# A change to a kernel

A Trainium2 kernel in Tile. Each change is traced through the code before it is run; then its result is given, and at the end why.

## The inputs

The reference program's inputs, by name, type and shape:

~~~text
x: float32 [4, 256, 256]
ctx_2048: float32 [4, 1601, 256]
pos_BxS2: int32 [4, 1601]
itok_BxS_4096_4607: int32 [4, 256]
mask_BxS2_bk0: bool [4, 1601]
L0_attn_qn_g: float32 [256]
L0_attn_qn_b: float32 [256]
L0_attn_kvn_g: float32 [256]
L0_attn_kvn_b: float32 [256]
L0_attn_Wq: float32 [256, 256]
L0_attn_bq: float32 [256]
L0_attn_Wkv: float32 [256, 512]
L0_attn_bkv: float32 [512]
L0_attn_Wo: float32 [256, 256]
L0_attn_bo: float32 [256]
L0_attn_ln_g: float32 [16]
L0_attn_ln_b: float32 [16]
L0_ffn_w_fc: float32 [1024, 256]
L0_ffn_w_proj: float32 [256, 1024]
L1_attn_norm_scale: float32 [256]
L1_attn_conv_w: float32 [256, 1, 4]
L1_attn_conv_b: float32 [256]
L1_attn_in_proj_w: float32 [768, 256]
L1_attn_dt_bias: float32 [256]
L1_attn_head_mix: float32 [16, 16]
L1_attn_out_proj_w: float32 [256, 256]
L1_xattn_Wq: float32 [2048, 256]
L1_xattn_Wk: float32 [512, 256]
L1_xattn_Wv: float32 [512, 256]
L1_xattn_Wo: float32 [256, 2048]
L1_xattn_q_norm_w: float32 [128]
L1_xattn_k_norm_w: float32 [128]
L1_ffn_w_gate: float32 [256, 8]
L1_ffn_wi_0: float32 [8, 256, 128]
L1_ffn_wi_1: float32 [8, 256, 128]
L1_ffn_wo: float32 [8, 128, 256]
~~~

## The kernel

This version passes the check below. Parts that the changes do not touch are left out, as marked.

~~~python
import math
from contextlib import ExitStack
import numpy as np
import concourse.bass as bass
import concourse.tile as tile
from concourse import mybir
from concourse._compat import with_exitstack
F32 = mybir.dt.float32
I32 = mybir.dt.int32
U8 = mybir.dt.uint8
BF16 = mybir.dt.bfloat16
AF = mybir.ActivationFunctionType
ALU = mybir.AluOpType
AX = mybir.AxisListType
PSUM = bass.MemoryType.PSUM
P = 128
B, S, D = 4, 256, 256
S2 = 1601
S2P = 1664
NC2 = 13
NKEY = S + S2
NCH = 15
NS = 12
H0, HD0 = 16, 16
NKV, REP, HD1 = 4, 4, 128
FF = 1024
NA = 3
NDB = 3
LAG = 6
NE, ME = 8, 128
NEG = -1.0e30
SCALE1 = float(np.float32(1.0) / np.sqrt(HD1).astype(np.float32))
QCLIP = 128.0 - 1e-6
PI_LO = 3.1415925
ROUND = 12582912.0
TWO_PI = (6.28125, 1.9340515e-3, 1.2556275e-6)
def _constants():
    f = np.float32
    p = np.arange(P)
    c = {}
    c["ident"] = np.eye(P, dtype=f)
    c["ones"] = np.ones((P, P), f)
    c["tri"] = np.where(p[None, :] <= p[:, None], 0.0, NEG).astype(f)
    c["hmask"] = (p[:, None] // HD0 == np.arange(8)[None, :]).astype(f)
    def interleaved(ang):
        cos, sin = np.cos(ang.astype(np.float64)), np.sin(ang.astype(np.float64))
        return np.repeat(cos, 2, 1), np.stack([-sin, sin], -1).reshape(len(ang), -1)
    def halves(ang):
        cos, sin = np.cos(ang.astype(np.float64)), np.sin(ang.astype(np.float64))
        return np.concatenate([cos, cos], 1), np.concatenate([-sin, sin], 1)
    t = np.arange(S, dtype=f)[:, None]
    freq0 = (np.arange(0, HD0, 2, dtype=f) / f(HD0)) * np.log(f(30000.0))
    freq1 = f(1.0) / f(10000.0) ** (np.arange(0, 16, 2, dtype=f) / f(16))
    for n, (cc, ss) in (("r0", interleaved(t * freq0[None])), ("r1", halves(t * freq1[None]))):
        for m, a in (("c", cc), ("s", ss)):
            c[n + m] = a.astype(f).reshape(2, P, 16).transpose(1, 0, 2).reshape(P, 32)
    freq2 = 1.0 / 10000.0 ** (np.arange(0, HD1, 2) / HD1)
    c["invf"] = np.broadcast_to(freq2.astype(f)[None], (P, 64))
    ch = p // 32
    same = ch[:, None] == ch[None, :]
    c["cum"] = (same & (p[:, None] <= p[None, :])).astype(f)
    c["first"] = (same & (p[:, None] % 32 == 0)).astype(f)
    last = p % 32 == 31
    k8 = np.arange(8)
    selc = [(last[:, None] & (4 * j + ch[:, None] <= k8[None])) for j in range(2)]
    sell = [(last[:, None] & (4 * j + ch[:, None] == k8[None])) for j in range(2)]
    c["selcum"] = np.stack(selc, 1).astype(f).reshape(P, 16)
    c["sellast"] = np.stack(sell, 1).astype(f).reshape(P, 16)
    c["selstab"] = np.broadcast_to((p == 31)[:, None], (P, 8)).astype(f)
    sx = np.zeros((P, 8), f)
    sx[:8] = k8[:, None] < k8[None]
    c["strict8"] = sx
    ex = np.zeros((P, 2, P), f)
    for j in range(2):
        ex[:8, j] = k8[:, None] == 4 * j + ch[None]
    c["expand"] = ex.reshape(P, 2 * P)
    c["dmask"] = (p[:, None] % 16 == np.arange(16)[None]).astype(f)
    c["iota8"] = np.broadcast_to((k8 - 8.0)[None], (P, 8)).astype(f)
    at, off = {}, 0
    for n, a in c.items():
        at[n] = (off, a.shape[1])
        off += a.shape[1]
    return np.ascontiguousarray(np.concatenate(list(c.values()), 1), dtype=f), at
_COLS = ("qg", "qb", "kg", "kb", "ns", "cb", "w0", "w1", "w2", "w3")
_ROWS = {"bqkv": (0, 768), "bo": (768, 256), "dtb": (1024, 256), "qnw": (1280, 128), "knw": (1408, 128)}
NROW = 1536
@with_exitstack
def decoder_kernel(ctx: ExitStack, tc: tile.TileContext, at, t, out):
    nc = tc.nc
    V, A, G, T = nc.vector, nc.scalar, nc.gpsimd, nc.tensor
    const = ctx.enter_context(tc.tile_pool(name="const", bufs=1))
    small = ctx.enter_context(tc.tile_pool(name="small", bufs=2))
    wk = ctx.enter_context(tc.tile_pool(name="wk", bufs=1))
    front = ExitStack()
    fr = front.enter_context(tc.tile_pool(name="fr", bufs=1))
    psum_of = ExitStack()
    ps = psum_of.enter_context(tc.tile_pool(name="ps", bufs=1, space=PSUM))
    ones = [4]
    count = [0]
    def uid():
        count[0] += 1
        return count[0]
    def p1(name):
        return ps.tile([P, 512], F32, tag="one", name=name, bufs=ones[0])
    def p2(name):
        return ps.tile([P, 1024], F32, tag="two", name=name, bufs=2)
    def fa(b, name, dt=F32):
        return fr.tile([P, 512], dt, tag=f"a{b}", name=name, bufs=NA)
    def fb(b, name):
        return fr.tile([P, 1024], F32, tag=f"b{b}", name=name, bufs=4)
    def db(name):
        return wk.tile([P, 1024], F32, tag="db", name=name, bufs=NDB)
    def sm(shape, tag, name, bufs=2, dt=F32):
        return small.tile(shape, dt, tag=tag, name=name, bufs=bufs)
    xs = []
    for b in range(B):
        xb = const.tile([P, 2, D], F32, tag=f"x{b}", name=f"x{b}")
        nc.sync.dma_start(out=xb, in_=t["x"][b].rearrange("(j p) d -> p j d", p=P))
        xs.append(xb)
    n_const = t["consts"].shape[1]
    cst = const.tile([P, n_const], F32, tag="cst", name="cst")
    nc.sync.dma_start(out=cst, in_=t["consts"])
    def cc(name):
        o, n = at[name]
        return cst[:, o : o + n]
    ident = cc("ident")
    cols = const.tile([P, 22], F32, tag="cols", name="cols")
    nc.sync.dma_start(out=cols, in_=t["cols"])
    def col(name, c):
        k = 2 * _COLS.index(name) + c
        return cols[:, k : k + 1]
    lng, lnb = cols[:, 20:21], cols[:, 21:22]
    qln = const.tile([P, 2], F32, tag="qln", name="qln")
    V.tensor_scalar(qln, cols[:, 20:22], 1.0 / math.sqrt(HD0), None, ALU.mult)
    nhalf = const.tile([P, 4], F32, tag="nhalf", name="nhalf")
    V.memset(nhalf, -0.5)
    hpi = const.tile([P, 1], F32, tag="hpi", name="hpi")
    V.memset(hpi, math.pi / 2)
    def row(r, name):
        o, n = _ROWS[name]
        nc.scalar.dma_start(out=r[:, 0:n], in_=t["rows"][:, o : o + n].to_broadcast([P, n]))
        return r[:, 0:n]
    qnw, knw = (row(const.tile([P, HD1], F32, tag=n, name=n), n) for n in ("qnw", "knw"))
    def weight(w, name, k0, k1, n0, n1, eng=None):
        c, n = (k1 - k0) // P, n1 - n0
        w = w[:, 0 : c * n].rearrange("p (c n) -> p c n", c=c)
        (eng or nc.sync).dma_start(out=w, in_=t[name][k0:k1, n0:n1].rearrange("(c p) n -> p c n", p=P))
        return w
    def moments(xb, nm):
        mv = sm([P, 2, 2], "mv", f"mv_{nm}")
        for j in range(2):
            st = sm([P, 6], "bnst", f"st_{nm}{j}")
            V.bn_stats(st, xb[:, j, :])
            V.bn_aggr(mv[:, j, :], st)
        return mv
    def rsqrt(v, eps, nm, n=2):
        e = sm([P, n], f"rse{n}", f"rse_{nm}")
        V.tensor_scalar(e, v, eps, 1e-30, ALU.add, ALU.max)
        r = sm([P, n], f"rsr{n}", f"rsr_{nm}")
        G.tensor_tensor(r, e, nhalf[:, :n], ALU.pow)
        return r
    def newton(v, nm, n):
        r = sm([P, n], f"nr{n}", f"nr_{nm}")
        ri = r.bitcast(I32)
        V.tensor_scalar(ri, v.bitcast(I32), 1, None, ALU.logical_shift_right)
        V.tensor_scalar(ri, ri, -1.0, float(0x5F3759DF), ALU.mult, ALU.add)
        q = sm([P, n], f"nq{n}", f"nq_{nm}")
        for _ in range(3):
            V.tensor_mul(q, r, r)
            V.scalar_tensor_tensor(q, v, -0.5, q, ALU.mult, ALU.mult)
            V.scalar_tensor_tensor(r, q, 1.5, r, ALU.add, ALU.mult)
        return r
    def twice_normed(mv, eps2, nm):
        arg = sm([P, 4], "arg", f"arg_{nm}")
        V.tensor_scalar(arg[:, 0:2], mv[:, :, 1], 1.0 + eps2, 1e-5 * eps2, ALU.mult, ALU.add)
        V.tensor_scalar(arg[:, 2:4], mv[:, :, 1], 1e-5, None, ALU.add)
        return rsqrt(arg, 0.0, nm, n=4)
    def centred(xh, xb, mv, r):
        xh = xh.rearrange("p (j d) -> p j d", j=2)
        nm = sm([P, 2], "nmr", f"nmr{uid()}", 4)
        V.scalar_tensor_tensor(nm, mv[:, :, 0], -1.0, r[:, 0:2], ALU.mult, ALU.mult)
        for j in range(2):
            A.activation(xh[:, j, :], xb[:, j, :], AF.Identity, bias=nm[:, j : j + 1], scale=r[:, j : j + 1])
        return xh
    def to_features(xh, nm):
        tp = p1(f"tp_{nm}")
        for c in range(2):
            for j in range(2):
                T.transpose(tp[:, c * 256 + j * P : c * 256 + (j + 1) * P], xh[:, j, c * P : (c + 1) * P], ident)
        return tp
    def fw(name, k, n0, n1, eng):
        w = fr.tile([P, (k // P) * (n1 - n0)], F32, tag=f"{name}{n0}", name=f"{name}{n0}")
        return weight(w, name, 0, k, n0, n1, eng)
    wqkv = fw("wqkv", D, 0, 768, nc.sync)
    bqkv, bo, dtb = (row(fr.tile([P, _ROWS[n][1]], F32, tag=n, name=n), n) for n in ("bqkv", "bo", "dtb"))
    wo0 = fw("wo0", D, 0, D, nc.sync)
    wfc = fw("wfc", D, 0, FF, nc.scalar)
    wpj = fw("wpj", FF, 0, D, nc.scalar)
    win = fw("win", D, 0, 768, nc.scalar)
    wout = fw("wout", D, 0, D, nc.scalar)
    identb = fr.tile([P, P], BF16, tag="identb", name="identb")
    G.tensor_copy(identb, ident)
    trib = fr.tile([P, 2, P], BF16, tag="trib", name="trib")
    G.memset(trib[:, 0, :], 0.0)
    G.tensor_copy(trib[:, 1, :], cc("tri"))
    gam = []
    kron = fr.tile([P, 2, 256], F32, tag="kron", name="kron")
    def shared_weights():
        for w in (wfc, wpj):
            nm = f"g{len(gam)}"
            w2 = w.rearrange("p c n -> p (c n)")
            part = sm([P, 1], "gpart", f"part{nm}")
            V.tensor_reduce(part, w2, AX.X, ALU.add, apply_absolute_value=True)
            pg = p1(f"pg{nm}")
            T.matmul(pg[:, 0:1], lhsT=cc("ones"), rhs=part, start=True, stop=True)
            gw = fr.tile([P, 1], F32, tag=nm, name=nm)
            V.tensor_scalar(gw, pg[:, 0:1], 1.0 / (FF * D), None, ALU.mult)
            hi = sm([P, 1], "ghi", f"hi{nm}")
            V.tensor_scalar(hi, gw, 1e-6, 0.5, ALU.add, ALU.mult)
            lo = sm([P, 1], "glo", f"lo{nm}")
            V.tensor_scalar(lo, hi, -1.0, None, ALU.mult)
            gam.append(gw)
            yield
            for i in range(2):
                wi = w2[:, i * 1024 : (i + 1) * 1024]
                neg = db(f"neg{nm}{i}")
                V.tensor_scalar(neg, wi, lo, None, ALU.is_lt)
                V.scalar_tensor_tensor(wi, wi, hi, neg, ALU.is_gt, ALU.subtract)
                yield
        hmr = fr.tile([P, 2, 16], F32, tag="hmr", name="hmr")
        nc.scalar.dma_start(out=hmr, in_=t["hmrep"])
        for c in range(2):
            V.tensor_mul(
                kron[:, c, :].rearrange("p (m d) -> p m d", d=16), hmr[:, c, :, None].to_broadcast([P, 16, 16]),
                cc("dmask")[:, None, :].to_broadcast([P, 16, 16]),
            )
        yield
    def self_attention(b):
# ... lines 239 to 245 left out
        yield
        xh = centred(fa(b, f"xh{b}"), xb, mv, rr)
        nrm = sm([P, 2], "nrm", f"nrm{b}")
        V.scalar_tensor_tensor(nrm, var, math.sqrt(D) * HD0 ** -0.25, rr[:, 2:4], ALU.mult, ALU.mult)
        n2 = sm([P, 2], "n2", f"n2{b}")
        V.tensor_mul(n2, nrm, nrm)
        V.tensor_scalar(n2, n2, 1.0 / HD0, None, ALU.mult)
        G.tensor_tensor(xb, xb, bo[:, None, :].to_broadcast([P, 2, D]), ALU.add)
        yield
        tp = to_features(xh, f"sa{b}")
        xx = fb(b, f"xqkv{b}").rearrange("p (e c t) -> p e c t", e=2, c=2)
        for c in range(2):
            V.tensor_scalar(xx[:, 0, c, :], tp[:, c * 256 : c * 256 + 256], col("qg", c), col("qb", c), ALU.mult, ALU.add)
        for c in range(2):
            A.activation(xx[:, 1, c, :], tp[:, c * 256 : c * 256 + 256], AF.Identity, bias=col("kb", c), scale=col("kg", c))
        yield
        qk = fb(b, f"qk{b}").rearrange("p (j n) -> p j n", j=2)
        for j in range(2):
            js = slice(j * P, (j + 1) * P)
            pq = p1(f"pq{b}{j}")
            for e in range(2):
                for c in range(2):
                    T.matmul(
                        pq[:, e * 256 : e * 256 + 256], lhsT=xx[:, e, c, js], rhs=wqkv[:, c, e * 256 : e * 256 + 256],
                        start=c == 0, stop=c == 1,
                    )
            V.tensor_add(qk[:, j, :], pq, bqkv[:, 0:512])
            yield
        v = fa(b, f"v{b}").rearrange("p (j d) -> p j d", j=2)
        pv = p1(f"pv{b}")
        for j in range(2):
            for c in range(2):
                T.matmul(
                    pv[:, j * 256 : j * 256 + 256], lhsT=xx[:, 1, c, j * P : (j + 1) * P], rhs=wqkv[:, c, 512:768],
                    start=c == 0, stop=c == 1,
                )
        V.tensor_add(v, pv.rearrange("p (j d) -> p j d", j=2), bqkv[:, None, 512:768].to_broadcast([P, 2, D]))
        hd = [P, 2, 32, HD0]
        q4 = qk.rearrange("p j (h d) -> p j h d", d=HD0)
        t1 = fb(b, f"t1{b}")
        t14 = t1.rearrange("p (j h d) -> p j h d", j=2, d=HD0)
        t2 = fb(b, f"t2{b}")
        rc = cc("r0c").rearrange("p (j d) -> p j d", j=2)
        rs = cc("r0s").rearrange("p (j d two) -> p j d two", j=2, two=2)
        for j in range(2):
            V.tensor_mul(t14[:, j], q4[:, j], rc[:, j, None, :].to_broadcast([P, 32, HD0]))
            q5 = qk[:, j, :].rearrange("p (h d two) -> p h d two", d=8, two=2)
            t25 = t2[:, j * 512 : j * 512 + 512].rearrange("p (h d two) -> p h d two", d=8, two=2)
            for e in range(2):
                G.tensor_tensor(t25[:, :, :, e], q5[:, :, :, 1 - e], rs[:, j, None, :, e].to_broadcast([P, 32, 8]), ALU.mult)
        yield
        V.tensor_add(t1, t1, t2)
        t13 = t1.rearrange("p (h d) -> p h d", d=HD0)
        mean = sm([P, 64], "hmean", f"hm{b}")
        V.tensor_reduce(mean, t13, AX.X, ALU.add)
        V.tensor_scalar(mean, mean, 1.0 / HD0, None, ALU.mult)
        V.tensor_sub(t13, t13, mean[:, :, None].to_broadcast([P, 64, HD0]))
        yield
        A.activation(t2, t1, AF.Square)
        ss = sm([P, 2, 32], "hss", f"hss{b}")
        V.tensor_reduce(ss, t2.rearrange("p (j h d) -> p j h d", j=2, d=HD0), AX.X, ALU.add)
        for j in range(2):
            V.tensor_scalar(ss[:, j, :], ss[:, j, :], n2[:, j : j + 1], 1e-5, ALU.mult, ALU.add)
        fac = newton(ss.rearrange("p j h -> p (j h)"), f"hf{b}", 64).rearrange("p (j h) -> p j h", j=2)
        for j in range(2):
            V.tensor_scalar(fac[:, j, :], fac[:, j, :], nrm[:, j : j + 1], None, ALU.mult)
        yield
        V.tensor_mul(t14, t14, fac[:, :, :, None].to_broadcast(hd))
        qkn = t1.rearrange("p (j n) -> p j n", j=2)
        yield
        tq = to_features(qkn[:, :, 0:256], f"q{b}")
        qT = fa(b, f"qT{b}")
        V.tensor_scalar(qT, tq, qln[:, 0:1], qln[:, 1:2], ALU.mult, ALU.add)
        tk = to_features(qkn[:, :, 256:512], f"k{b}")
        kT = fa(b, f"kT{b}")
        A.activation(kT, tk, AF.Identity, bias=lnb, scale=lng)
        kT = kT.rearrange("p (c t) -> p c t", c=2)
        qT = qT.rearrange("p (c t) -> p c t", c=2)
        a = fb(b, f"a{b}")[:, 0:512].rearrange("p (j d) -> p j d", j=2)
        yield
        for g in range(4):
            c, h0 = g // 2, 4 * (g % 2)
            qm = fb(b, f"qm{b}{g}").rearrange("p (h t) -> p h t", h=4)
            G.tensor_tensor(
                qm, qT[:, c, None, :].to_broadcast([P, 4, S]), cc("hmask")[:, h0 : h0 + 4, None].to_broadcast([P, 4, S]), ALU.mult
            )
            yield
            for j in range(2):
                js = slice(j * P, (j + 1) * P)
                nk = P * (j + 1)
                sc = p2(f"sc{b}{j}{g}")
                s3 = sc[:, 0 : 4 * nk].rearrange("p (h k) -> p h k", h=4)
                per = 512 // nk
                for i in range(0, 4, per):
                    mask = trib[:, None, 1 - j : 2, :].to_broadcast([P, per, j + 1, P]).rearrange("p h i k -> p h (i k)")
                    T.matmul(s3[:, i : i + per, :], lhsT=identb, rhs=mask, start=True, stop=False)
                    for hh in range(i, i + per):
                        T.matmul(
                            s3[:, hh, :], lhsT=qm[:, hh, js], rhs=kT[:, c, 0:nk], start=False, stop=hh == i + per - 1,
                        )
                mx = sm([P, 4], "mx4", f"mx{b}{j}{g}", 4)
                V.tensor_reduce(mx, s3, AX.X, ALU.max, negate=True)
                yield
                e = fb(b, f"sm{b}{j}{g}").rearrange("p (h k) -> p h k", h=4)
                sums = sm([P, 4], "sums", f"sum{b}{j}{g}", 4)
                for hh in range(4):
                    A.activation(
                        e[:, hh, 0:nk], s3[:, hh, :], AF.Exp, bias=mx[:, hh : hh + 1],
                        accum_out=sums[:, hh : hh + 1],
                    )
                V.reciprocal(sums, sums)
                yield
                pT = fb(b, f"pT{b}{j}{g}").rearrange("p (k n) -> p k n", k=2)
                for kc in range(j + 1):
                    tp = p1(f"tpp{b}{j}{g}{kc}")
                    for hh in range(4):
                        T.transpose(tp[:, hh * P : (hh + 1) * P], e[:, hh, kc * P : (kc + 1) * P], ident)
                    A.copy(pT[:, kc, :], tp)
                yield
                po = p1(f"po{b}{j}{g}")
                for hh in range(4):
                    hs = slice((4 * g + hh) * 16, (4 * g + hh + 1) * 16)
                    for kc in range(j + 1):
                        T.matmul(
                            po[:, hh * 16 : hh * 16 + 16], lhsT=pT[:, kc, hh * P : (hh + 1) * P], rhs=v[:, kc, hs],
                            start=kc == 0, stop=kc == j,
                        )
                V.tensor_mul(
                    a[:, j, g * 64 : g * 64 + 64].rearrange("p (h d) -> p h d", d=16),
                    po[:, 0:64].rearrange("p (h d) -> p h d", d=16), sums[:, :, None].to_broadcast([P, 4, 16]),
                )
                yield
        ta = to_features(a, f"a{b}")
        aT = fb(b, f"aT{b}")[:, 0:512].rearrange("p (c t) -> p c t", c=2)
        A.copy(aT.rearrange("p c t -> p (c t)"), ta)
        yield
        pw = p1(f"pw{b}")
        for j in range(2):
            for c in range(2):
                T.matmul(
                    pw[:, j * 256 : j * 256 + 256], lhsT=aT[:, c, j * P : (j + 1) * P], rhs=wo0[:, c, :], start=c == 0, stop=c == 1
                )
        xf = xb.rearrange("p j d -> p (j d)")
        V.tensor_add(xf, xf, pw)
        yield
    def memory_attention(b):
        xb = xs[b]
        last = S2 - 12 * P
        mk = sm([NC2, P], "mk", f"mk{b}", 1, U8)
        V.memset(mk, 0.0)
        nc.sync.dma_start(out=mk[0:12, :], in_=t["mask"][b, 0 : 12 * P].rearrange("(c p) -> c p", p=P))
        nc.sync.dma_start(out=mk[12:13, 0:last], in_=t["mask"][b : b + 1, 12 * P : S2])
        mf = sm([NC2, P], "mf", f"mf{b}", 1)
        V.tensor_scalar(mf, mk, -1.0, -NEG, ALU.add, ALU.mult)
        cnt = sm([NC2, 1], "cnt", f"cnt{b}", 1)
        V.tensor_reduce(cnt, mk, AX.X, ALU.max)
        pm = p1(f"xpm{b}")
        T.transpose(pm[:, 0:NC2], mf, ident[0:NC2, 0:NC2])
        T.matmul(pm[:, 64:65], lhsT=cc("ones")[0:NC2, :], rhs=cnt, start=True, stop=True)
        mb = sm([P, NC2], "mb", f"mb{b}")
        V.tensor_copy(mb, pm[:, 0:NC2])
# ... lines 407 to 410 left out
        yield
        xh = centred(fa(b, f"xxh{b}"), xb, mv, r1)
        tp = to_features(xh, f"xa{b}")
        hT = fa(b, f"hT{b}")
        A.copy(hT, tp)
        hT = hT.rearrange("p (c t) -> p c t", c=2)
        yield
        ss = []
        for i in range(4):
            n = 4 if i < 3 else 1
            r = P if i < 3 else last
            w = 512 if i < 3 else last
            cT = db(f"xcT{b}{i}")[:, 0 : 2 * w].rearrange("p (c n) -> p c n", c=2)
            nc.sync.dma_start(out=cT, in_=t["ctxT"][b][:, i * 512 : i * 512 + w].rearrange("(c p) n -> p c n", p=P))
            sc = p2(f"xsc{b}{i}").rearrange("p (k q) -> p k q", k=4)
            for k in range(n):
                for c in range(2):
                    T.matmul(sc[0:r, k, :], lhsT=cT[:, c, k * P : k * P + r], rhs=hT[:, c, :], start=c == 0, stop=c == 1)
            s = fb(b, f"xs{b}{i}").rearrange("p (k q) -> p k q", k=4) if i < 3 else fa(b, f"xs{b}{i}")[:, None, 0:S]
            for k in range(n):
                A.activation(s[0:r, k, :], sc[0:r, k, :], AF.Identity, bias=mb[0:r, 4 * i + k : 4 * i + k + 1])
            ss.append(s)
            yield
        acc = fb(b, f"xacc{b}").rearrange("p (k q) -> p k q", k=4)
        V.tensor_tensor(acc, ss[0], ss[1], ALU.max)
        V.tensor_tensor(acc, acc, ss[2], ALU.max)
        V.tensor_tensor(acc[0:last, 0, :], acc[0:last, 0, :], ss[3][0:last, 0, :], ALU.max)
        V.tensor_tensor(acc[:, 0:2, :], acc[:, 0:2, :], acc[:, 2:4, :], ALU.max)
        V.tensor_tensor(acc[:, 0, :], acc[:, 0, :], acc[:, 1, :], ALU.max)
# ... lines 440 to 462 left out
        po = p1(f"xpo{b}")
# ... lines 464 to 487 left out
    def quantised(xn, nm):
        g = sm([P, 1], "qg", f"qg{nm}")
        V.tensor_reduce(g, xn, AX.X, ALU.max, apply_absolute_value=True)
        V.tensor_scalar(g, g, QCLIP / 128.0, None, ALU.mult)
        ng = sm([P, 1], "qng", f"qng{nm}")
        V.tensor_scalar(ng, g, -1.0, None, ALU.mult)
        V.tensor_scalar(xn, xn, g, ng, ALU.min, ALU.max)
# ... lines 495 to 503 left out
        tp = to_features(xh, f"ff{b}")
# ... lines 505 to 508 left out
        hs = []
# ... lines 510 to 563 left out
        tp = to_features(xh, f"ss{b}")
# ... lines 565 to 593 left out
        A.activation(gate, pgt, AF.Tanh, scale=0.5)
# ... lines 595 to 599 left out
        pf = p2(f"pf{b}").rearrange("p (j n) -> p j n", j=2)
# ... lines 601 to 616 left out
        A.activation(dt, dt, AF.Ln, bias=1.0)
# ... lines 618 to 622 left out
        T.matmul(pc, lhsT=cc("cum"), rhs=dtf, start=True, stop=True)
# ... lines 624 to 627 left out
        T.matmul(p0, lhsT=cc("first"), rhs=dtf, start=True, stop=True)
        e, ls = el[:, 0:512], el[:, 512:1024]
        V.tensor_add(ls, lg, p0)
        A.activation(e, ls, AF.Exp, scale=-1.0)
# ... lines 632 to 634 left out
        T.matmul(pu, lhsT=cc("cum"), rhs=e, start=True, stop=True)
# ... lines 636 to 655 left out
        A.activation(en, ncd, AF.Exp, scale=-1.0)
# ... lines 657 to 692 left out
    def ea(name):
        return s5["wb"].tile([P, 512], F32, tag="ea", name=name, bufs=4)
    def experts(b):
        xb = xs[b]
        wgt = sm([P, 2, NE], "wgt", f"wgt{b}", 1)
# ... lines 698 to 706 left out
        tp = to_features(xh, f"mo{b}")
# ... lines 708 to 737 left out
        V.tensor_scalar(w1, w2, 1.0, None, ALU.add)
        V.reciprocal(w1, w1)
        V.tensor_scalar(w1, w1, 0.5, None, ALU.mult)
        V.tensor_mul(w2, w2, w1)
        gts = sm(s8, "gts", f"gts{b}", 1)
        V.tensor_mul(gts, hots[0], w1[:, :, None].to_broadcast(s8))
        V.tensor_mul(hots[1], hots[1], w2[:, :, None].to_broadcast(s8))
        V.tensor_add(gts, gts, hots[1])
        yield
        for e2 in range(0, NE, 2):
            wi = db(f"wi{b}{e2}").rearrange("p (i c n) -> p i c n", i=2, c=2)
            for i, name in enumerate(("wi0", "wi1")):
                nc.sync.dma_start(
                    out=wi[:, i], in_=t[name][:, e2 * ME : (e2 + 2) * ME].rearrange("(c p) n -> p c n", p=P)
                )
            we = weight(s5["wb"].tile([P, 512], F32, tag="we", name=f"we{b}{e2}", bufs=2), "woe", e2 * ME, (e2 + 2) * ME, 0, D)
            for f in range(2):
# ... lines 755 to 762 left out
                it = ea(f"it{b}{e}")[:, 0:256]
                A.activation(it, ph[:, 0:256], AF.Tanh, scale=0.5)
                V.scalar_tensor_tensor(it, it, 1.0, ph[:, 0:256], ALU.add, ALU.mult)
                V.tensor_mul(it, it, ph[:, 256:512])
                yield
                pe = p1(f"mpe{b}{e}")
                for j in range(2):
                    T.matmul(pe[:, j * 256 : j * 256 + 256], lhsT=it[:, j * P : (j + 1) * P], rhs=we[:, f, :], start=True, stop=True)
                for j in range(2):
                    V.scalar_tensor_tensor(
                        xb[:, j, :], pe[:, j * 256 : j * 256 + 256], gts[:, j, e : e + 1], xb[:, j, :], ALU.mult, ALU.add
                    )
                yield
        nc.sync.dma_start(out=out[b].rearrange("(j p) d -> p j d", p=P), in_=xb)
        yield
    def before(b):
        for stage in (self_attention, memory_attention, feed_forward, recurrence):
            yield from stage(b)
    s5 = {}
    def s_tile(name):
        return s5["wb"].tile([P, 2, 512], F32, tag="s", name=name, bufs=NS)
    def run(gen):
        for _ in gen:
            pass
    bt = {}
    gt = {}
    NPAIR = 8
    LAST = NKEY - 14 * P
    def angles(b):
        d = bt.setdefault(b, {})
        pi = wk.tile([P, NCH], I32, tag="pi", name=f"pi{b}")
        nc.sync.dma_start(out=pi, in_=t["pos"][b])
        pf = wk.tile([P, NCH], F32, tag="pf", name=f"pf{b}")
        V.tensor_copy(pf, pi)
        sh = [P, NCH, 64]
        ang, sn = (
            (s5["wb"].tile([P, 960], F32, tag=n, name=f"{n}{b}") if s5 else fb(B - 1, f"{n}{b}"))[:, 0 : NCH * 64].rearrange(
                "p (a b) -> p a b", a=NCH
            )
            for n in ("ang", "sn")
        )
        V.tensor_mul(ang, pf[:, :, None].to_broadcast(sh), cc("invf")[:, None, :].to_broadcast(sh))
        yield
        V.tensor_scalar(sn, ang, 1.0 / (2 * math.pi), ROUND, ALU.mult, ALU.add)
        yield
        V.tensor_scalar(sn, sn, ROUND, None, ALU.subtract)
        yield
        for c in TWO_PI:
            V.scalar_tensor_tensor(ang, sn, -c, ang, ALU.mult, ALU.add)
            yield
        V.tensor_scalar(ang, ang, PI_LO, -PI_LO, ALU.min, ALU.max)
        yield
        A.activation(sn, ang, AF.Sin)
        A.activation(ang, ang, AF.Abs)
        A.activation(ang, ang, AF.Sin, bias=hpi, scale=-1.0)
        d["angles"] = (ang, sn)
        yield
    def tables(b, only="kq"):
        d = bt[b]
        ang, sn = d["angles"]
        for nm, n, w in (("k", NCH, knw), ("q", 2, qnw)):
            if nm not in only:
                continue
            tb = [P, n, 64]
            ctab = wk.tile([P, n, HD1], F32, tag=f"c{nm}", name=f"ctab{nm}{b}")
            stab = wk.tile([P, n, HD1], F32, tag=f"s{nm}", name=f"stab{nm}{b}")
            wlo, whi = w[:, None, 0:64].to_broadcast(tb), w[:, None, 64:128].to_broadcast(tb)
            d[nm] = (ctab, stab)
            V.tensor_mul(ctab[:, :, 0:64], ang[:, 0:n, :], wlo)
# ... lines 832 to 836 left out
    def normed_tokens(b):
        mv = moments(xs[b], f"xb{b}")
        r1 = rsqrt(mv[:, :, 1], 1e-5, f"xb{b}")
        bt[b]["centred"] = lambda: centred(s5["wb"].tile([P, 512], F32, tag="xh", name=f"bxh{b}"), xs[b], mv, r1)
    def token_features(b):
        tp = to_features(bt[b]["xh"], f"xb{b}")
        yT = s5["wb"].tile([P, 2, S], F32, tag="yT", name=f"yTb{b}")
        A.copy(yT.rearrange("p c t -> p (c t)"), tp)
        bt[b]["yT"] = yT
    def rope_tiles(nm):
        place, deep = (s5["wb"], 4) if s5 else (fr, 1)
        sq = place.tile([P, 4, HD1], F32, tag="sqr", name=f"sq{nm}")
        r = place.tile([P, 4, HD1], F32, tag="rope", name=f"rope{nm}", bufs=deep)
        u = place.tile([P, 4, HD1], F32, tag="ropu", name=f"ropu{nm}", bufs=min(deep, 2))
        return sq, r, u
    def rotate(src, ctab, stab, sq, r, u):
        A.activation(sq, src, AF.Square)
        V.tensor_mul(r, src, ctab)
        V.tensor_mul(u[:, :, 0:64], src[:, :, 64:128], stab[:, :, 0:64])
        V.tensor_mul(u[:, :, 64:128], src[:, :, 0:64], stab[:, :, 64:128])
    def factor(sq, r, u, n, nm, mean, eps, rn):
        G.tensor_tensor(r[:, 0:n, :], r[:, 0:n, :], u[:, 0:n, :], ALU.add)
        ss = sm([P, 4], "ss4", f"ss{nm}", 4)
        V.tensor_reduce(ss[:, 0:n], sq[:, 0:n, :], AX.X, ALU.add)
        V.tensor_scalar(ss[:, 0:n], ss[:, 0:n], mean, eps, ALU.mult, ALU.add)
        G.tensor_tensor(rn, ss[:, 0:n], nhalf[:, 0:n], ALU.pow)
    def normed(r, rn, n):
        for q in range(n):
            A.activation(r[:, q, :], r[:, q, :], AF.Copy, scale=rn[:, q : q + 1])
    def tiles(b, g):
        if (b, g) not in gt:
            gt[b, g] = {
                "kT": (s5["wb"] if g % 2 else wk).tile([P, NKEY], F32, tag="kT", name=f"kTb{b}{g}"),
                "v": (s5["wb"] if g % 2 else wk).tile([P, NCH, HD1], F32, tag="v", name=f"vb{b}{g}"),
                "kn": sm([P, NCH], f"kn{g % 2}", f"kn{b}{g}", 1),
                "wkv": weight(
                    wk.tile([P, 512], F32, tag="wkv", name=f"wkv{b}{g}", bufs=2), "wkv1", 0, D, g * 256, (g + 1) * 256
                ),
            }
        return gt[b, g]
    def prep_q(b, g, j):
        d, e = bt[b], tiles(b, g)
        if j == 0:
            e["wq"] = weight(
                s5["wb"].tile([P, 1024], F32, tag="wq", name=f"wq{b}{g}", bufs=2), "wq1", 0, D, g * 512, (g + 1) * 512
            )
            e["qT"] = s5["wb"].tile([P, 4, S], F32, tag="qT", name=f"qTb{b}{g}", bufs=2)
        nm = f"q{b}{g}{j}"
# ... lines 885 to 895 left out
        tp = p1(f"tp{nm}")
# ... lines 897 to 899 left out
    def load_wo(b, g):
        w = s5["wb"].tile([P, 1024], F32, tag="wo", name=f"wo{b}{g}", bufs=2)
        gt[b, g]["wo"] = weight(w, "wo1", g * 512, (g + 1) * 512, 0, D)
    def prep_kv(b, g, i):
        d, e = bt[b], tiles(b, g)
        nm = f"k{b}{g}{i}"
# ... lines 906 to 925 left out
        tp = p1(f"tp{nm}")
# ... lines 927 to 960 left out
    class Pair:
        def __init__(self, b, g, h):
            self.b, self.g, self.h, self.nm = b, g, h, f"{b}{g}{h}"
            self.s = []
            self.rows = [P] * (NPAIR - 1) + [LAST]
            self.wide = [2] * (NPAIR - 1) + [1]
        def score(self, c):
# ... lines 968 to 972 left out
            if c == 0:
                self.acc = s5["wb"].tile([P, 512], F32, tag="acc", name=f"acc{self.nm}")
# ... lines 975 to 983 left out
        def maximum(self):
            nm, acc = self.nm, self.acc
            tm = p1(f"tm{nm}")
            for i in range(4):
                T.transpose(tm[:, i * P : (i + 1) * P], acc[:, i * P : (i + 1) * P], ident)
            mq = sm([P, 4], "mq", f"mq{nm}")
            V.tensor_reduce(mq, tm.rearrange("p (i k) -> p i k", i=4), AX.X, ALU.max)
            yield
            self.bc = ps.tile([P, 512], F32, tag="bc", name=f"bc{nm}")
            for i in range(4):
                T.transpose(self.bc[:, i * P : (i + 1) * P], mq[:, i : i + 1].to_broadcast([P, P]), ident)
        def exponential(self, c):
            n, w, s = self.rows[c], self.wide[c], self.s[c]
            V.tensor_tensor(
                s[0:n, 0:w, :], s[0:n, 0:w, :], self.bc[0:n, None, :].to_broadcast([n, w, 512]), ALU.subtract
            )
            A.activation(s[0:n, 0:w, :], s[0:n, 0:w, :], AF.Exp)
            if c == 1:
                self.sum = s5["wb"].tile([P, 2, 512], F32, tag="sum", name=f"sum{self.nm}")
                G.tensor_tensor(self.sum, self.s[0], s, ALU.add)
            elif c > 1:
                G.tensor_tensor(self.sum[0:n, 0:w, :], self.sum[0:n, 0:w, :], s[0:n, 0:w, :], ALU.add)
        def weigh(self, c):
            e = gt[self.b, self.g]
            if c == 0:
                self.po = ps.tile([P, 512], F32, tag="po", name=f"bpo{self.nm}")
            n = self.rows[c]
            for i in range(self.wide[c]):
                k = 2 * c + i
                T.matmul(self.po, lhsT=e["v"][0:n, k, :], rhs=self.s[c][0:n, i, :], start=k == 0, stop=k == NCH - 1)
        def finish(self):
            b, g, nm = self.b, self.g, self.nm
            e, su = gt[b, g], self.sum
            G.tensor_tensor(su[:, 0, :], su[:, 0, :], su[:, 1, :], ALU.add)
            aT = s5["wb"].tile([P, 512], F32, tag="aT", name=f"aT{nm}", bufs=3)
            e[self.h] = aT
            A.copy(aT, self.po)
            yield
            ts = p1(f"ts{nm}")
            for i in range(4):
                T.transpose(ts[:, i * P : (i + 1) * P], su[:, 0, i * P : (i + 1) * P], ident)
            rs = sm([P, 4], "rs", f"rs{nm}")
            V.tensor_reduce(rs, ts.rearrange("p (i k) -> p i k", i=4), AX.X, ALU.add)
            V.reciprocal(rs, rs)
            yield
            rb = p1(f"rb{nm}")
            for i in range(4):
                T.transpose(rb[:, i * P : (i + 1) * P], rs[:, i : i + 1].to_broadcast([P, P]), ident)
            V.tensor_mul(aT, aT, rb)
            yield
# ... lines 1034 to 1039 left out
                            pw[:, j * 256 : j * 256 + 256], lhsT=e[h - h % 2][:, o : o + P], rhs=e["wo"][:, h, :],
                            start=h == 0, stop=h == 3,
                        )
                xf = xs[b].rearrange("p j d -> p (j d)")
                V.tensor_add(xf, xf, pw)
    side = before_head(0, 0)
    said = None
    tern = shared_weights()
    gens = [before(b) for b in range(B)]
    alive, tick = B, 0
    while alive:
        alive = 0
        for b, gen in enumerate(gens):
            if tick < LAG * b or next(gen, run) is not run:
                alive += 1
        if tick > 2:
            next(tern, None)
        if tick > 24 and tick % 4 == 0 and said != "context":
            said = next(side)
        tick += 1
    front.close()
    psum_of.close()
    s5["wb"] = ctx.enter_context(tc.tile_pool(name="wb", bufs=1))
    ps = ctx.enter_context(tc.tile_pool(name="ps5", bufs=1, space=PSUM))
    ones[0] = 6
    run(side)
    heads = [(b, g) for b in range(B) for g in range(NKV)]
    pairs = [Pair(b, g, h) for b, g in heads for h in (0, 2)]
    QA, KA, HB, HC = (3, 7), (11, 13, 15, 17), 3, 6
    DE, DW = 10, 11
    places, taken = {}, set()
    STEPS = NPAIR * len(pairs) + DW + 5
    def put(place, gen, last=False, bank=False):
        while bank and place in taken:
            place += 1
        if bank:
            taken.add(place)
        places.setdefault(place, []).append((gen, last))
        return place
    def loader(b, g):
        load_wo(b, g)
        yield
    def tokens(b):
        normed_tokens(b)
        yield
        bt[b]["xh"] = bt[b]["centred"]()
        yield
        token_features(b)
        yield
    for n, pair in enumerate(pairs):
        e = NPAIR * n + NPAIR - 1
        gen = pair.maximum()
        put(2 * e + 3, gen, bank=True)
        put(2 * e + 4, gen, True)
        e += DW
        gen = pair.finish()
        put(2 * e + 1, gen)
        put(2 * e + 4, gen, bank=True)
        put(2 * e + 7, gen, pair.h == 0, bank=True)
        if pair.h:
            put(2 * e + 10, gen, True, bank=True)
    for k, (b, g) in enumerate(heads):
        base = 32 * (k - 1)
        if k:
            if g == 0:
# ... lines 1105 to 1107 left out
                gen = tokens(b)
                for i, o in enumerate((-8, -6, -3)):
                    put(base + o, gen, i == 2, i == 2)
                for o, n in ((-5, "q"), (-3, "q"), (7, "k"), (11, "k")):
                    gen = tables(b, n) if o in (-5, 7) else gen
                    put(base + o, gen, o in (-3, 11))
            for f, when in ((prep_q, QA), (prep_kv, KA)):
                for i, o in enumerate(when):
                    gen = f(b, g, i)
                    spot = put(base + 2 * o, gen, bank=f is prep_q)
# ... lines 1118 to 1127 left out
    def others(place):
        for gen, last in places.pop(place, ()):
            if last:
                run(gen)
            else:
                next(gen)
# ... lines 1134 to 1147 left out
def kernel(**inputs):
# ... lines 1149 to 1151 left out
    consts, at = _constants()
# ... lines 1153 to 1158 left out
    def two(a):
        return a.reshape(2, P).T
    conv = i["L1_attn_conv_w"].reshape(D, 4)
    cols = [
        two(i["L0_attn_qn_g"]), two(i["L0_attn_qn_b"]), two(i["L0_attn_kvn_g"]), two(i["L0_attn_kvn_b"]),
        two(i["L1_attn_norm_scale"]), two(i["L1_attn_conv_b"]), *(two(conv[:, k]) for k in range(4)),
        np.tile(i["L0_attn_ln_g"], 8)[:, None], np.tile(i["L0_attn_ln_b"], 8)[:, None],
# ... lines 1166 to 1197 left out
    for name, a in arrays.items():
        a = np.ascontiguousarray(a)
        feed[f"in_{name}"] = a
        aps[name] = nc.dram_tensor(f"in_{name}", a.shape, mybir.dt.from_np(a.dtype), kind="ExternalInput").ap()
    out = nc.dram_tensor("out", (B, S, D), F32, kind="ExternalOutput").ap()
# ... lines 1203 to 1207 left out
~~~

## The check

Each version is built for the chip and then run in the instruction-level simulator with its race detector on. The run must end, and the outputs must be finite and agree with the reference within bounds. A version can fail by a data race, a semaphore race, a deadlock, NaN or inf, wrong values, a read of memory that it has not written, or a refusal by the build. The simulator fills memory that was never written with NaN and refuses most reads of bytes that still belong to an earlier tile. Tile gives a tile its slot at its first write; tiles of one tag take their slots in the order in which the code first writes them, while other ready work may be reordered; a deadlock over slots is found when the kernel is built.

## Change 1, to the kernel above

~~~diff
--- before.py
+++ after.py
@@ -41,7 +41,7 @@
     c["ident"] = np.eye(P, dtype=f)
     c["ones"] = np.ones((P, P), f)
     c["tri"] = np.where(p[None, :] <= p[:, None], 0.0, NEG).astype(f)
-    c["hmask"] = (p[:, None] // HD0 == np.arange(8)[None, :]).astype(f)
+    c["par"] = (p[:, None] // HD0 % 2 == np.arange(2)[None, :]).astype(f)
     def interleaved(ang):
         cos, sin = np.cos(ang.astype(np.float64)), np.sin(ang.astype(np.float64))
         return np.repeat(cos, 2, 1), np.stack([-sin, sin], -1).reshape(len(ang), -1)
@@ -130,8 +130,9 @@
         k = 2 * _COLS.index(name) + c
         return cols[:, k : k + 1]
     lng, lnb = cols[:, 20:21], cols[:, 21:22]
-    qln = const.tile([P, 2], F32, tag="qln", name="qln")
-    V.tensor_scalar(qln, cols[:, 20:22], 1.0 / math.sqrt(HD0), None, ALU.mult)
+    qln = const.tile([P, 2, 2], F32, tag="qln", name="qln")
+    for e in range(2):
+        V.tensor_scalar(qln[:, e, :], cols[:, 20:22], 1.0 / math.sqrt(HD0), cc("par")[:, e : e + 1], ALU.mult, ALU.mult)
     nhalf = const.tile([P, 4], F32, tag="nhalf", name="nhalf")
     V.memset(nhalf, -0.5)
     hpi = const.tile([P, 1], F32, tag="hpi", name="hpi")
@@ -200,9 +201,8 @@
     wout = fw("wout", D, 0, D, nc.scalar)
     identb = fr.tile([P, P], BF16, tag="identb", name="identb")
     G.tensor_copy(identb, ident)
-    trib = fr.tile([P, 2, P], BF16, tag="trib", name="trib")
-    G.memset(trib[:, 0, :], 0.0)
-    G.tensor_copy(trib[:, 1, :], cc("tri"))
+    trib = fr.tile([P, P], BF16, tag="trib", name="trib")
+    G.tensor_copy(trib, cc("tri"))
     gam = []
     kron = fr.tile([P, 2, 256], F32, tag="kron", name="kron")
     def shared_weights():
@@ -314,66 +314,86 @@
         qkn = t1.rearrange("p (j n) -> p j n", j=2)
         yield
         tq = to_features(qkn[:, :, 0:256], f"q{b}")
-        qT = fa(b, f"qT{b}")
-        V.tensor_scalar(qT, tq, qln[:, 0:1], qln[:, 1:2], ALU.mult, ALU.add)
+        qm = fb(b, f"qm{b}").rearrange("p (e n) -> p e n", e=2)
+        V.tensor_scalar(qm[:, 0, :], tq, qln[:, 0, 0:1], qln[:, 0, 1:2], ALU.mult, ALU.add)
+        A.activation(qm[:, 1, :], tq, AF.Identity, bias=qln[:, 1, 1:2], scale=qln[:, 1, 0:1])
         tk = to_features(qkn[:, :, 256:512], f"k{b}")
         kT = fa(b, f"kT{b}")
         A.activation(kT, tk, AF.Identity, bias=lnb, scale=lng)
         kT = kT.rearrange("p (c t) -> p c t", c=2)
-        qT = qT.rearrange("p (c t) -> p c t", c=2)
-        a = fb(b, f"a{b}")[:, 0:512].rearrange("p (j d) -> p j d", j=2)
-        yield
-        for g in range(4):
-            c, h0 = g // 2, 4 * (g % 2)
-            qm = fb(b, f"qm{b}{g}").rearrange("p (h t) -> p h t", h=4)
-            G.tensor_tensor(
-                qm, qT[:, c, None, :].to_broadcast([P, 4, S]), cc("hmask")[:, h0 : h0 + 4, None].to_broadcast([P, 4, S]), ALU.mult
-            )
-            yield
-            for j in range(2):
-                js = slice(j * P, (j + 1) * P)
-                nk = P * (j + 1)
-                sc = p2(f"sc{b}{j}{g}")
-                s3 = sc[:, 0 : 4 * nk].rearrange("p (h k) -> p h k", h=4)
-                per = 512 // nk
-                for i in range(0, 4, per):
-                    mask = trib[:, None, 1 - j : 2, :].to_broadcast([P, per, j + 1, P]).rearrange("p h i k -> p h (i k)")
-                    T.matmul(s3[:, i : i + per, :], lhsT=identb, rhs=mask, start=True, stop=False)
-                    for hh in range(i, i + per):
+        a = fa(b, f"a{b}").rearrange("p (j d) -> p j d", j=2)
+        yield
+        for c in range(2):
+            for e in range(2):
+                nm = f"{b}{c}{e}"
+                mx = sm([P, 2, 4], "mx4", f"mx{nm}", 4)
+                sums = sm([P, 2, 4], "sums", f"sum{nm}", 4)
+                scs, es = [], []
+                for u in range(2):
+                    sc = p2(f"sc{nm}{u}").rearrange("p (h k) -> p h k", h=2)
+                    for h in range(2):
                         T.matmul(
-                            s3[:, hh, :], lhsT=qm[:, hh, js], rhs=kT[:, c, 0:nk], start=False, stop=hh == i + per - 1,
+                            sc[:, h, 0:512].rearrange("p (i k) -> p i k", i=4)[:, 0:3:2, :], lhsT=identb,
+                            rhs=trib[:, None, :].to_broadcast([P, 2, P]), start=True, stop=False,
                         )
-                mx = sm([P, 4], "mx4", f"mx{b}{j}{g}", 4)
-                V.tensor_reduce(mx, s3, AX.X, ALU.max, negate=True)
+                    scs.append(sc)
+                for u in range(2):
+                    for h in range(2):
+                        r = slice(32 * (2 * u + h), 32 * (2 * u + h + 1))
+                        q0 = c * 256
+                        T.matmul(scs[u][:, h, 0:128], lhsT=qm[r, e, q0 : q0 + P], rhs=kT[r, c, 0:P], start=False, stop=False)
+                        T.matmul(scs[u][:, h, 128:384], lhsT=qm[r, e, q0 + P : q0 + 256], rhs=kT[r, c, :], start=False, stop=True)
+                for u in range(2):
+                    V.tensor_reduce(mx[:, 0, 2 * u : 2 * u + 2], scs[u][:, :, 0:128], AX.X, ALU.max, negate=True)
+                    V.tensor_reduce(mx[:, 1, 2 * u : 2 * u + 2], scs[u][:, :, 128:384], AX.X, ALU.max, negate=True)
                 yield
-                e = fb(b, f"sm{b}{j}{g}").rearrange("p (h k) -> p h k", h=4)
-                sums = sm([P, 4], "sums", f"sum{b}{j}{g}", 4)
-                for hh in range(4):
-                    A.activation(
-                        e[:, hh, 0:nk], s3[:, hh, :], AF.Exp, bias=mx[:, hh : hh + 1],
-                        accum_out=sums[:, hh : hh + 1],
+                for u in range(2):
+                    ex = fb(b, f"sm{nm}{u}").rearrange("p (h k) -> p h k", h=2)
+                    for h in range(2):
+                        for j, k in enumerate((slice(0, 128), slice(128, 384))):
+                            i = 2 * u + h
+                            A.activation(
+                                ex[:, h, k], scs[u][:, h, k], AF.Exp, bias=mx[:, j, i : i + 1], accum_out=sums[:, j, i : i + 1]
+                            )
+                    es.append(ex)
+                V.reciprocal(sums.rearrange("p j h -> p (j h)"), sums.rearrange("p j h -> p (j h)"))
+                yield
+                pT = fb(b, f"pT{nm}").rearrange("p (h t) -> p h t", h=4)
+                for u in range(2):
+                    tp = p1(f"tpp{nm}{u}")
+                    for h in range(2):
+                        for j in range(2):
+                            T.transpose(tp[:, (2 * h + j) * P : (2 * h + j + 1) * P], es[u][:, h, j * P : (j + 1) * P], ident)
+                    A.copy(pT[:, 2 * u : 2 * u + 2, :].rearrange("p h t -> p (h t)"), tp)
+                tp = p1(f"tpq{nm}")
+                for u in range(2):
+                    for h in range(2):
+                        T.transpose(tp[:, (2 * u + h) * P : (2 * u + h + 1) * P], es[u][:, h, 256:384], ident)
+                for u in range(2):
+                    src = tp[:, 2 * u * P : 2 * (u + 1) * P].rearrange("p (h t) -> p h t", h=2)
+                    V.tensor_copy(es[u][:, :, 384:512], src)
+                yield
+                po = p1(f"po{nm}")
+                for i in range(4):
+                    f = slice(c * P + 32 * i, c * P + 32 * i + 32)
+                    T.matmul(po[32 * i : 32 * i + 32, 0:256], lhsT=v[:, 0, f], rhs=pT[:, i, :], start=True, stop=False)
+                for i in range(4):
+                    f = slice(c * P + 32 * i, c * P + 32 * i + 32)
+                    T.matmul(
+                        po[32 * i : 32 * i + 32, 128:256], lhsT=v[:, 1, f], rhs=es[i // 2][:, i % 2, 384:512], start=False, stop=True
                     )
-                V.reciprocal(sums, sums)
+                oT = es[0][:, 0, 0:256]
+                A.copy(oT, po[:, 0:256])
                 yield
-                pT = fb(b, f"pT{b}{j}{g}").rearrange("p (k n) -> p k n", k=2)
-                for kc in range(j + 1):
-                    tp = p1(f"tpp{b}{j}{g}{kc}")
-                    for hh in range(4):
-                        T.transpose(tp[:, hh * P : (hh + 1) * P], e[:, hh, kc * P : (kc + 1) * P], ident)
-                    A.copy(pT[:, kc, :], tp)
-                yield
-                po = p1(f"po{b}{j}{g}")
-                for hh in range(4):
-                    hs = slice((4 * g + hh) * 16, (4 * g + hh + 1) * 16)
-                    for kc in range(j + 1):
-                        T.matmul(
-                            po[:, hh * 16 : hh * 16 + 16], lhsT=pT[:, kc, hh * P : (hh + 1) * P], rhs=v[:, kc, hs],
-                            start=kc == 0, stop=kc == j,
-                        )
-                V.tensor_mul(
-                    a[:, j, g * 64 : g * 64 + 64].rearrange("p (h d) -> p h d", d=16),
-                    po[:, 0:64].rearrange("p (h d) -> p h d", d=16), sums[:, :, None].to_broadcast([P, 4, 16]),
-                )
+                tb = p1(f"tb{nm}")
+                for j in range(2):
+                    T.transpose(tb[:, j * P : (j + 1) * P], oT[:, j * P : (j + 1) * P], ident)
+                for j in range(2):
+                    V.tensor_mul(
+                        a[:, j, c * P : (c + 1) * P].rearrange("p (r e d) -> p r e d", e=2, d=16)[:, :, e, :],
+                        tb[:, j * P : (j + 1) * P].rearrange("p (r e d) -> p r e d", e=2, d=16)[:, :, e, :],
+                        sums[:, j, :, None].to_broadcast([P, 4, 16]),
+                    )
                 yield
         ta = to_features(a, f"a{b}")
         aT = fb(b, f"aT{b}")[:, 0:512].rearrange("p (c t) -> p c t", c=2)
~~~

### Trace

1. Diff, in order.
   - Constants: `hmask` (8 columns) becomes `par` (2 columns), so offsets in `cst` shift.
   - `qln` goes from [P,2] to [P,2,2], scaled by `par`.
   - `trib` goes from [P,2,P] to [P,P]; its memset is removed.
   - `qT` (tag `a{b}`) is dropped. One `qm` (tag `b{b}`) holds both parities for all groups, and `a` moves from tag `b{b}` to `a{b}`.
   - The loop of 4 groups by 2 query halves becomes 4 passes (c, e). Each takes two `two` tiles, two `sm` tiles and one `pT` (tag `b{b}`), plus `tpp`, `tpq`, `po` and `tb` in tag `one`; `mx` and `sums` become [P,2,4].

2. Constants. `par[p]` is 1 for the parity of p // 16. `cc` looks up offsets by name, and both printed uses of `hmask` and the middle index of `trib` are gone. `qln[:, e, :]` multiplies the two LN columns by a [P,1] fp32 scalar from `cst`, whose DMA precedes it. Scale and bias are both masked, so the wrong-parity rows of `qm` become exact zeros. Closed.

3. Are the score banks accumulated correctly? Each `sc[:, h, :]` is 512 fp32, one 2 KiB bank. The mask matmul has `start=True` and writes blocks 0 and 2 (columns 0–127 and 256–383). By the Trainium skill's page on PSUM, it clears the whole bank's bits and sets only its addressed columns. Query half 0 adds to columns 0–127. The write to 128–383 overwrites 128–255, where bits are clear, and adds the triangle on 256–383. Those are keys 0–127 unmasked and keys 128–255 masked for query half 1. Closed on values.

4. Do the row tiles collide? u=0 uses rows 0–31 and 32–63 in two banks; u=1 uses 64–95 and 96–127 in two others. Each bank receives one 32-row tile, after a full-height mask matmul that covers every row group. The skill's page on TensorE permits starts 0, 32, 64 and 96. No pair of different 32-row tiles shares a bank within a pass.

5. Is the weighted sum laid out correctly? For i = 2u+h, `pT[:, i, 0:128]` is keys 0–127 by query half 0, and 128–255 is the same keys by half 1. `tpq` holds keys 128–255 by half 1 and is copied to columns 384–511 of `es`, which no exponential wrote and the copy fills before the matmul. `po[32*i : 32*i + 32, 0:256]` clears only its own quadrant; the second loop adds to columns 128–255. All rows have K=128, so only column tiles differ. Row 32r+16e+d of `oT` matches the `(r e d)` view, and `sums[:, j, r]` belongs to head 8c+2r+e. `oT` overwrites columns 0–255 of `es[0]` after their transposes. Values close.

6. Tag `two` has 2 slots, and both are now held by one pass. Another batch's masks wait for these exponentials, which come one tick later in the code. Those exponentials need no later `two` tile, so this alone forms no cycle. In tag `a{b}`, `xh` is finished and `v`, `kT`, `a` make 3 of `NA` = 3. The attention's tag `one` tiles are evacuated in the step that writes them.

7. Tag `b{b}` has `bufs=4`. For one batch alone a pass holds `qm`, `sm` u=0, `sm` u=1 and `pT`: exactly 4. `qm` is read by all four passes, so it stays. `es[0]` stays until `tb`, and `es[1]` until the second `po` loop; both sit behind `pT`. The old code held `a` over all groups while later tiles came and went, so slots come from a free pool rather than by rotation. Batches 0 to 2 fit with nothing spare.

8. Does anything else use tag `b3`? Yes: `angles` writes `ang` and `sn` through `fb(B - 1, f"{n}{b}")` while `s5` is empty. `side = before_head(0, 0)` is stepped when `tick > 24 and tick % 4 == 0`, hence first at tick 28, then 32, after the batches' steps. The body of `before_head` is left out, so its first action is not printed. In `angles`, the first step writes `ang`; the next, four ticks later, first writes `sn`.

9. Batch 3's schedule. It starts at tick 18 (`LAG * b`). Counting printed yields from step 0: `centred` is step 1, `xx` 2, `qk` 3 and 4, `v` 5, then 6, 7, 8, and `qm`/`kT` at 9 (tick 27). Pass 0 scores at tick 28, `sm` tiles at 29, `pT` at 30, `po` at 31, `tb` at 32. If `angles` leads, the order in tag `b3` is `qm`, `ang`, `sm0`, `sm1`, `pT`, ..., `sn`.
   - Slots: `qm` 1, `ang` 2, `sm0` 3, `sm1` 4. `pT` needs a fifth.
   - `qm` is released after pass 3, whose scores need the `two` slots cycled through later exponentials, which need later `b3` tiles.
   - `ang` is released after its cosine and the tables, but `A.activation(sn, ang, AF.Sin)` precedes and `sn` is first written after `pT` in the tag's order.
   - `sm0` and `sm1` wait for transposes and matmuls that need `pT`.
   Every holder waits on `pT`. An extra hidden yield in lines 239–245 moves `pT` to tick 31, still before `sn`.

10. Does the same order trap the earlier version, which would refute the reading? There, `qm` was at tick 28, then `ang`, `e` at 30, `pT` at 31, `a` at 32. `qm`, `ang`, `e`, `pT` are 4; `e` is freed by the transposes before `a` needs its slot, and `pT` is freed by `po` before `sn`. Then `ang` and `sn` finish and leave. A start at tick 32 would have put `a`, `qm`, `ang`, `e` and `pT` before `sn`, five tiles, in a version known to pass. So a start at tick 28 fits, while starts inside batch 3's later passes do not. A start after its attention would take about nine earlier yields.

11. Weighing. Arithmetic, masks, bits and row tiles close. The riskiest access is the first write of `pT` of batch 3: with `ang` in the tag, five tiles are needed from four slots before `sn` can be written. The cycle follows from code order, not timing, and would be found at the build. The remaining doubt is the unprinted start of `before_head`. The forecast is a deadlock over slots.

Verdict before the run: it deadlocks (chance of passing: 27 in 100).

### Result

The version deadlocked.

~~~text
DeadlockException: Deadlock detected!
Tile wkv02_4095 (needed by I-4096, InstDMACopy from kernel.py::148) is waiting for a slot of tag 'wkv' of pool 'wk' (bufs=2); all of that tag's slots are held by wkv00_2995, wkv01_3676.
Tile wgt1_8264 (needed by I-8265, InstDMACopy from kernel.py::718) is waiting for a slot of tag 'wgt' of pool 'small' (bufs=1); all of that tag's slots are held by wgt0_6063.
Tile mk2_1861 (needed by I-1862, InstMemset from kernel.py::415) is waiting for a slot of tag 'mk' of pool 'small' (bufs=1); all of that tag's slots are held by mk1_1584.
Tile mf1_1588 (needed by I-1589, InstTensorScalarPtr from kernel.py::419) is waiting for a slot of tag 'mf' of pool 'small' (bufs=1); all of that tag's slots are held by mf0_1271.
Tile cnt1_1590 (needed by I-1591, InstTensorReduce from kernel.py::421) is waiting for a slot of tag 'cnt' of pool 'small' (bufs=1); all of that tag's slots are held by cnt0_1273.
Tile xcT03_1540 (needed by I-1541, InstDMACopy from kernel.py::444) is waiting for a slot of tag 'db' of pool 'wk' (bufs=3); all of that tag's slots are held by xcT00_1393, xcT01_1450, xcT02_1501.
Tile pi3_7925 (needed by I-7926, InstDMACopy from kernel.py::814) is waiting for a slot of tag 'pi' of pool 'wk' (bufs=1); all of that tag's slots are held by pi2_5724.
Tile pf2_5726 (needed by I-5727, InstTensorCopy from kernel.py::816) is waiting for a slot of tag 'pf' of pool 'wk' (bufs=1); all of that tag's slots are held by pf1_3757.
Tile pT300_1206 (needed by I-1212, InstTensorCopy from kernel.py::367) is waiting for a slot of tag 'b3' of pool 'fr' (bufs=4); all of that tag's slots are held by ang0_1135, qm3_1059, sm3000_1173, sm3001_1178.
If the tiles on a line above must be live at the same time, raise bufs= for their tag or give some of them another tag.
  line 1223, in kernel: with tile.TileContext(nc) as tc:
~~~

## Trying a fix

Step 9 found it: `pT300_1206` wants a fifth slot of tag `b3` (`bufs=4`), held by `ang0_1135`, `qm3_1059`, `sm3000_1173` and `sm3001_1178`. Splitting the first writes of `ang` and `sn` is now fatal; both must come after pass 0, together, with the same number of yields.

~~~diff
--- before.py
+++ after.py
@@ -822,6 +822,6 @@
             for n in ("ang", "sn")
         )
+        yield
         V.tensor_mul(ang, pf[:, :, None].to_broadcast(sh), cc("invf")[:, None, :].to_broadcast(sh))
-        yield
         V.tensor_scalar(sn, ang, 1.0 / (2 * math.pi), ROUND, ALU.mult, ALU.add)
         yield
~~~

At tick 32 batch 3 has issued `tb`, so pass 0 no longer needs a slot. Only `qm` must stay; `ang` and `sn` then come side by side, and their chain needs no further `b3` tile, so a later `sm` can wait for them. No space is added and later callers meet the same yields. The tick rests likely on the left-out `before_head`. The crowded tag `two`, or an error in the new attention arithmetic which the deadlock hid, could still fail. Chance of passing: 77 in 100.

The patched version stopped with an error in the simulator.

~~~text
RuntimeError: I-308: start=False matmul into sc0000_301 accumulates into some of its elements and overwrites others (their has_written bits differ): an earlier matmul of the group wrote a different footprint
~~~

### A second try, on top of the first

The deadlock is gone: the patched version was built and ran until a second fault, which the deadlock had hidden, showed. The message names `I-308`, a `start=False` matmul into `sc0000_301`. For `c`, `e` and `u` all 0, the mask matmul with `start=True` clears the bank's bits and writes blocks 0 and 2 only, so columns 128 to 255 keep clear bits. The following write to `sc[:, h, 128:384]` would overwrite 128 to 255 and add on 256 to 383. Step 3 relied on that mixture; the simulator refuses it. The line that set it off is the new mask with `[:, 0:3:2, :]`, together with the removed zero half of `trib`. This repair sets every bit that the wide matmul meets: triangle, zero, triangle, zero over the bank gives that with a two-block `trib`, for all passes.

~~~diff
--- before.py
+++ after.py
@@ -202,6 +202,7 @@
     identb = fr.tile([P, P], BF16, tag="identb", name="identb")
     G.tensor_copy(identb, ident)
-    trib = fr.tile([P, P], BF16, tag="trib", name="trib")
-    G.tensor_copy(trib, cc("tri"))
+    trib = fr.tile([P, 2, P], BF16, tag="trib", name="trib")
+    G.tensor_copy(trib[:, 0, :], cc("tri"))
+    G.memset(trib[:, 1, :], 0.0)
     gam = []
     kron = fr.tile([P, 2, 256], F32, tag="kron", name="kron")
@@ -334,6 +335,7 @@
                     for h in range(2):
                         T.matmul(
-                            sc[:, h, 0:512].rearrange("p (i k) -> p i k", i=4)[:, 0:3:2, :], lhsT=identb,
-                            rhs=trib[:, None, :].to_broadcast([P, 2, P]), start=True, stop=False,
+                            sc[:, h, :].rearrange("p (i k) -> p i k", i=2), lhsT=identb,
+                            rhs=trib[:, None, 0:2, :].to_broadcast([P, 2, 2, P]).rearrange("p h i k -> p h (i k)"),
+                            start=True, stop=False,
                         )
                     scs.append(sc)
~~~

The mask now writes all 512 columns of its bank, one matmul's limit, so both score matmuls only add: the triangle on 0 to 127 and 256 to 383, zero on 128 to 255. Columns 384 to 511 are never read. `trib` returns to its earlier 512 bytes per partition. The weighted sum already adds over uniform bits. The remaining risk is a race or wrong value in the row-tiled attention, which has not run to its end; the build itself already passed. Chance of passing: 83 in 100.

The patched version passed the check.

The run bears out slots, bits and values; it was not on a chip. The first patch removes the slot cycle. The second only quiets the check: a chip that chooses element by element would form the same scores without it. The first try's "both must come after pass 0" is too strong: written together between `qm3` and `sm3000`, `ang` and `sn` could also finish. Its tick 32 rests on the left-out `before_head`. Given up: `ang` starts one side step later and `trib` is not halved. Tag `b3` stays shared.

## Why change 1 failed

Two rules decide the case. Tiles of one tag get their slots in the order of their first writes, which is Tile's rule; the holders come from the message. Before the change each group and query half used one `e` tile, and the transposes that released it wrote only PSUM tiles, so `pT` could take its slot and the late `sn` did no harm. Now both `sm` tiles stay until work that needs `pT` is done.

The second rule is the simulator's: a `start=False` matmul that it checks, as here, must find the `has_written` bits of its output all set or all clear. By the Trainium skill's page on PSUM a chip chooses element by element, so it would overwrite the middle block and add on the masked one, the sum that step 3 worked out. Only the simulator objects to that matmul. The old mask covered every key column, zero half included, and so kept the bits uniform.

On a chip. The build stops while the instructions are being ordered, so no program exists and nothing reaches a chip.

The trace in hindsight. The forecast of a slot deadlock was right. Step 9 decided it, and it rested on a guess at the left-out start of `before_head`; the result settles that `ang0` was written between `qm3` and `sm3000`. One claim of step 10 is false. It says that a start at tick 32 would have put five tiles before `sn` in the earlier version. Group 0's `qm` is last read there by the `j=1` scores at tick 33, before `e` and `pT` at ticks 34 and 35, so at most `a`, `ang`, `e` and `pT` need be live, and the earlier pass does not rule that start out. The next claim of step 10, that starts inside batch 3's later passes do not fit, is not supported either: `e` can leave before `pT` takes a slot, since its transposes write only PSUM.

Step 3 read the bits rightly: columns 128–255 clear, 256–383 set. It closed the point on values, and step 11 counted the bits as closed, but the check refuses one matmul over both states. That fault stayed hidden until the build passed. The zero masking, the row tiles and the weighted sum of steps 2, 4 and 5 stay in the patched version, which passed.

To carry over. When a change makes tiles of a tag live longer or more of them live at once, count the live tiles against `bufs` including every other user of that tag, here `fb(B - 1, ...)` in `angles`, in the order of first writes. When it narrows the matmul that opens a group, work out which bits each later `start=False` matmul meets: a chip adds or overwrites by element, while this simulator refuses a mixture in a matmul that it checks, as here.
